# A change to a kernel

A Trainium2 kernel in raw Bass. Each change is traced through the code before it is run; then its result is given, and at the end why.

## The inputs

From the reference program:

~~~python
kernel_name = 'mk_gnn_ffn_d1_gnn_r8_9b7e7c'
~~~

The reference program's inputs, by name, type and shape:

~~~text
x: float32 [1250, 768]
src: int32 [21250]
dst: int32 [21250]
L0_gnn_W1: float32 [1024, 768]
L0_gnn_att_src1: float32 [8, 128]
L0_gnn_att_dst1: float32 [8, 128]
L0_gnn_b1: float32 [1024]
L0_gnn_W2: float32 [768, 1024]
L0_gnn_att_src2: float32 [1, 768]
L0_gnn_att_dst2: float32 [1, 768]
L0_gnn_b2: float32 [768]
L0_ffn_fc1_w: float32 [384, 768]
L0_ffn_fc1_b: float32 [384]
L0_ffn_fc2_w: float32 [768, 384]
L0_ffn_fc2_b: float32 [768]
L0_ffn_gate_pair: float32 [6, 2, 768]
L0_ffn_atom_in_w: float32 [5, 384, 768]
L0_ffn_atom_in_b: float32 [5, 384]
L0_ffn_atom_out_w: float32 [5, 768, 384]
L0_ffn_atom_out_b: float32 [5, 768]
L0_ffn_balance_bias: float32 [6, 2]
~~~

## The kernel

This version passes the check below. Parts that the changes do not touch are left out, as marked.

~~~python
from contextlib import ExitStack
import concourse.bass as bass
from concourse import mybir
F32 = mybir.dt.float32
F32R = mybir.dt.float32r
F16 = mybir.dt.float16
I32 = mybir.dt.int32
ACT = mybir.ActivationFunctionType
ALU = mybir.AluOpType
RMAX = bass.bass_isa.ReduceOp.max
N, D = 1250, 768
H, C = 8, 128
HC = H * C
FH = 384
NE = 21250
NP = 125
NT = N // NP
NG = NT // 2
# ... lines 19 to 23 left out
NW = NT * SUB
# ... lines 25 to 30 left out
KD, KC, KF = D // 128, HC // 128, FH // 128
HALF = D // 2
NCLS, NATOM = 6, 5
TOK = 32
QW = D // 4
UNIT0, PIECE = 256, 128
UNITS = [range(0, 8), range(8, NATOM * KF)]
SLOPE = 0.2
EPS = 1e-16
# ... lines 40 to 45 stand in the diff
ROWT = FUSED - 1
ROWN = ROWT * NP
WH = HC + 2 * H
THIRDS = ((6, 0, 352), (7, 352, 704), (5, 704, WH))
# ... lines 50 to 61 left out
def ds(start, size):
    return bass.ds(start, size)
def alone(engine):
    engine.nop(nofuse=True)
def freed(engine, semaphore, value):
    if not (isinstance(value, int) and value <= 0):
        engine.wait_ge(semaphore, value)
# ... lines 69 to 74 stand in the diff
    return 2 if (i, j) == (NG - 1, 1) else 6
def gnn_ffn_kernel(nc, x, src_cols, dst_cols, dst_rows, W1, W1T, as1T, ad1T, b1c, W2, W2T, as2T, ad2T,
                   b2, fc1T, fc1b, fc2T, fc2b, gate_pair, atom_inT, atom_inb, atom_outT, atom_outb,
                   balance, out):
# ... lines 79 to 81 left out
    rden_d = nc.dram_tensor("reciprocal_scratch", (H, N), F32).ap()
    ctx = ExitStack()
    with ctx:
        def sb(name, shape, dt=F32, where=ctx):
            return where.enter_context(nc.sbuf_tensor(name, shape, dt))
        def sem(name):
            return ctx.enter_context(nc.semaphore(name))
        ident = sb("ident", [128, 128])
        zeros16 = sb("zeros16", [NP, 128], F16)
        att1 = sb("att1", [C, 2, H])
        att2 = sb("att2", [128, 2, KD])
        attz = sb("attz", [C, H, 2 * H])
        watt1 = sb("watt1", [128, KD, 2 * H])
        watt2 = sb("watt2", [128, KC, 2])
        nad1 = sb("nad1", [NP, H, NT])
        nad2 = sb("nad2", [NP, NT])
        b1_sb = sb("b1_sb", [C, H])
# ... lines 99 to 104 left out
        w1n_sb = sb("w1n_sb", [C, H, D], F32, w_ctx)
# ... lines 106 to 122 left out
        w2_sb = sb("w2_sb", [128, KC, D + 2], F32, w_ctx)
        w_ctx.close()
        w2_lo = sb("w2_lo", [128, KC, D + 2], F32R)
# ... lines 126 to 129 left out
        h1Tt_lo = [sb(f"h1Tt_lo{p}", [C, H, NP], F32R, lo_ctx) for p in range(2)]
        rdT = [sb(f"rdT{p}", [C, H, NP], F32, lo_ctx) for p in range(2)]
# ... lines 132 to 201 left out
        p3 = ExitStack()
        asb = [sb("asb0", [128, 2, N], F32, p3), None]
        L = [sb(f"L{r}", [NP, N], F32, p3) for r in range(4)]
        asb[1] = sb("asb1", [128, 2, N], F32, p3)
        nadh = [sb(f"nadh{q}", [NP, NT], F32, p3) for q in range(2)]
        mx = [sb(f"mx{q}", [NP, NT], F32, p3) for q in range(2)]
# ... lines 208 to 218 stand in the diff
        p4 = ExitStack()
        w2_ctx = ExitStack()
        w2_hi = sb("w2_hi", [128, KC, D + 2], F32R, w2_ctx)
        w2_ctx.close()
# ... lines 223 to 227 left out
        h1Tt_hi = [sb(f"h1Tt_hi{p}", [C, H, NP], F32R, hi_ctx) for p in range(2)]
# ... lines 229 to 266 left out
        bank = [ctx.enter_context(nc.psum_tensor(f"bank{b}", [128, 512], F32)) for b in range(8)]
# ... lines 268 to 270 left out
        ffn_in, bias_in, edges_in = sem("ffn_in"), sem("bias_in"), sem("edges_in")
# ... lines 272 to 291 left out
        nmr_ready, asb_first = sem("nmr_ready"), sem("asb_first")
        as1c_out, row1_full, row1_out = sem("as1c_out"), sem("row1_full"), sem("row1_out")
        head_first = sem("head_first")
        head_in = [sem(f"head_in{q}") for q in range(2)]
# ... lines 296 to 302 stand in the diff
        row_full, row_out = sem("row_full"), sem("row_out")
        lct_in, bo_in, t5_high = sem("lct_in"), sem("bo_in"), sem("t5_high")
        stt5, max5, nm5_ready, exp5 = sem("stt5"), sem("max5"), sem("nm5_ready"), sem("exp5")
        t5_full, t5_evac, y_full, y_evac = sem("t5_full"), sem("t5_evac"), sem("y_full"), sem("y_evac")
        dn5_done, rden5_done, agg5 = sem("dn5_done"), sem("rden5_done"), sem("agg5")
        x5_in, xb_done = sem("x5_in"), sem("xb_done")
# ... lines 309 to 326 left out
        def _(sp):
# ... lines 328 to 356 left out
            sp.dma_start(b1_sb[:, :], b1c).then_inc(bias_in, 16)
            sp.dma_start(fc1b_sb[:, :], fc1b).then_inc(bias_in, 16)
# ... lines 359 to 364 left out
            def load_features(q, h):
                for a, b in ROWS:
                    sp.dma_start(h1s[q][a:b, :, :], h1_d[:, ds(h * C, C)].rearrange("(s p) c -> p s c", p=NP)[a:b, :, :]
                                 ).then_inc(head_in[q], 16)
            def load_logits(q, h):
                row = row_d[ds(h, 1), :, :].rearrange("a b n -> a (b n)")
                sp.dma_start(asb[q][:, :, :].rearrange("p b n -> p (b n)"), row.to_broadcast([128, 2 * N])
# ... lines 372 to 374 left out
            sp.dma_start(asb[0][:, :, 0:ROWN], row_d[0:1, :, 0:ROWN].to_broadcast([128, 2, ROWN])
# ... lines 376 to 381 left out
            for a, b in ROWS:
                sp.dma_start(h1s[0][a:b, 0:8, :], h1_d[0:FIRST, 0:C].rearrange("(s p) c -> p s c", p=NP)[a:b, :, :]
                             ).then_inc(head_first, 16)
            sp.wait_ge(h1_stored[0], TWO * NG)
            for a, b in ROWS:
                sp.dma_start(h1s[0][a:b, 8, :], h1_d[FIRST:FIRST + NP, 0:C][a:b, :]).then_inc(head_first, 16)
# ... lines 388 to 392 left out
            sp.wait_ge(rows_stored, 32)
            sp.wait_ge(xt_full, NT)
            load_logits(1, 1)
            load_features(1, 1)
# ... lines 397 to 427 stand in the diff
            def lc_load(n):
                if n > 0:
                    sp.wait_ge(max5, n)
# ... lines 431 to 439 left out
            def load_atom(s):
                which, a = atoms[s]
                if s >= 3:
                    sp.wait_ge(atom_used, s - 2)
                sp.dma_start(atom_w[s % 3][:, :].rearrange("p (k n) -> p k n", k=KD if s < NATOM else KF),
# ... lines 445 to 451 stand in the diff
            lc_load(2)
            sp.dma_start(b2_sb[:, :], b2.to_broadcast([128, D])).then_inc(bias_in, 16)
            sp.dma_start(fc2b_sb[:, :], fc2b.to_broadcast([128, D])).then_inc(bias_in, 16)
# ... lines 455 to 463 left out
            for r, rows in enumerate(([r for _, r in ATOM_SRC], [l for l, _ in ATOM_SRC])):
                for n in range(0, NCLS):
                    sp.dma_start(bo[n:n + 1, r, :], atom_outb[rows[n]:rows[n] + 1, :]).then_inc(bo_in, 16)
# ... lines 467 to 499 left out
        def _(pool):
            pool.memset(ident[:, :], 0.0).then_inc(consts_made, 1)
            pool.wait_ge(consts_made, 1)
            pool.affine_select(out=ident[:, :], in_=ident[:, :], compare_op=ALU.not_equal, fill=1.0,
# ... lines 504 to 519 left out
            def scale_by_sums(t):
                p = t % 2
                pool.wait_ge(sq_ready, t)
                pool.tensor_scalar(var[p][:, :], mv[p][:, 1:2], 1.0 / D, LN_EPS, ALU.mult, ALU.add).then_inc(rstd_ready, 1)
                pool.wait_ge(rstd_ready, 2 * t)
                pool.tensor_tensor(rstd[:, t:t + 1], var[p][:, :], powers[:, 0:1], ALU.pow).then_inc(rstd_ready, 1)
                if t not in CENTRED:
                    pool.wait_ge(rstd_ready, 2 * t + 1)
                    pool.wait_ge(xn_ready, 1)
                    pool.tensor_scalar(nmr[p][:, :], stats[p][:, 0, 0:1], rstd[:, t:t + 1], None, ALU.mult
# ... lines 530 to 544 left out
            def add_bias(n):
                pool.wait_ge(x5_in, TWO * (n + 1))
                pool.tensor_tensor(x5[:, :], x5[:, :], b2_sb[0:NP, :], ALU.add).then_inc(xb_done, 1)
            def start_out(n):
# ... lines 549 to 551 left out
                pool.tensor_tensor(x2f[j][:, :], x2[j][:, :], fc2b_sb[0:NP, :], ALU.add).then_inc(x2f_done[j], 1)
# ... lines 553 to 564 left out
            pool.wait_ge(agg_done, NG * H)
# ... lines 566 to 568 left out
            pool.wait_ge(bias_in, 16 * 4)
# ... lines 570 to 578 left out
        def _(act):
# ... lines 580 to 587 left out
            act.dma_start(w1n_sb[:, :, :], W1.rearrange("(h c) d -> c h d", c=C)).then_inc(w1n_in, 16)
            def normalise(t):
# ... lines 590 to 592 left out
                act.activation(xn[p][:, :], xin[p][:, :], ACT.Identity, bias=nmr[p][:, 0:1],
                               scale=rstd[:, t:t + 1]).then_inc(xn_ready, 1)
# ... lines 595 to 609 left out
            def log_counts(t):
                act.wait_ge(cnt_full, t + 1)
                freed(act, lc_stored[t % 2], TWO * (t // 2))
                for b in range(3):
                    c0, c1 = b * 2 * GW, min((b + 1) * 2 * GW, SUB * GW)
                    last = act.activation(LCw[t % 2][:, c0:c1], bank[b][0:NP, 0:c1 - c0], ACT.Ln,
                                          bias=tiny[:, 0:1], scale=2.0)
                last.then_inc(ln_done, 1)
            def features_out(t):
# ... lines 619 to 621 left out
                scale = 1.0
                if t in CENTRED:
                    act.wait_ge(rstd_ready, 2 * t + 1)
                    scale = rstd[:, t:t + 1]
# ... lines 626 to 628 left out
                for b, c0, c1 in pieces:
                    c1 = min(c1, HC)
                    c = act.activation(h1st[t % 2][:, c0:c1], bank[b][0:NP, 0:c1 - c0], ACT.Copy, scale=scale)
                    if c0 != pieces[-1][1]:
                        c.then_inc(h1_piece, 1)
                if 0 < t < FUSED:
                    freed(act, rows_full, t - 1)
                    freed(act, col_done, t - 1)
                    c = act.activation(cols[t % 2][:, :], bank[5][0:NP, LOGIT0:LOGIT0 + 2 * H], ACT.Copy, scale=scale)
                c.then_inc(h1_out, 1)
            def centre_first():
                act.wait_ge(stat_step, 3)
                act.activation(xn[0][:, :], xin[0][:, :], ACT.Identity, bias=nmr[0][:, 0:1], scale=1.0).then_inc(xn_ready, 1)
            def means(t):
# ... lines 643 to 646 left out
                act.activation(xn[p][:, :], xin[p][:, :], ACT.Identity, bias=0.0, scale=1.0,
                               accum_out=mv[p][:, 0:1]).then_inc(mean_step, 1)
                act.wait_ge(mean_step, 2 * t - 1)
                act.activation(stats[p][:, 0, 0:1], mv[p][:, 0:1], ACT.Copy, scale=-1.0 / D).then_inc(mean_step, 1)
                act.wait_ge(mean_step, 2 * t)
            def centre(t):
                p = t % 2
                act.activation(xn[p][:, :], xin[p][:, :], ACT.Identity, bias=stats[p][:, 0, 0:1], scale=1.0
# ... lines 655 to 658 left out
            def squares(t):
                p = t % 2
                freed(act, rstd_ready, 2 * t - 4)
                act.activation(xn[p][:, :], xin[p][:, :], ACT.Square, bias=stats[p][:, 0, 0:1], scale=1.0,
# ... lines 663 to 673 left out
            for k in range(KD):
                act.wait_ge(w1_in[k // 2], 16)
                act.copy(w1_hi[:, k, 0:HC], w1_sb[:, k, 0:HC]).then_inc(w1_hi_done, 1)
# ... lines 677 to 710 left out
            def exp(hh, k, first=False, last=False):
                if last:
                    return
                q, g, n, h = at(hh, k, 0)
                act.wait_ge(nm_ready, n + 1)
                for j in range(2):
                    r, t = (2 * k + j) % 4, 2 * g + j
                    e = act.activation(L[r][:, :], L[r][:, :], ACT.Exp, bias=nm[q][:, t:t + 1], scale=1.0,
                                       accum_out=den[q][:, t:t + 1])
                e.then_inc(exp_done, 1)
            def evac(hh, k, first=False, last=False):
                lag = 1
                if (first and k < lag) or (last and k - lag >= 2 * NG):
                    return
                q, g, n, h = at(hh, k, lag)
                for b in range(5):
                    act.wait_ge(tb_full, NG * n + b + 1)
                    if b == 0 and not (first and k - lag < 2):
                        act.wait_ge(agg_done, n + -1)
# ... lines 730 to 735 stand in the diff
                    return
                q, g, n, h = at(hh, k, lag)
                if first and k == lag:
                    for p in range(2):
                        act.wait_ge(h1_stored[p], TWO * NG)
                    act.wait_ge(rows_stored, 32)
                act.wait_ge(agg_done, n + 1)
                act.copy(hT[:, ds(h, 1), g * GW:(g + 1) * GW].rearrange("c h n -> c (h n)"),
                         bank[2 + (k - lag) % 2][:, 0:GW]).then_inc(agg_out, 1)
# ... lines 745 to 750 stand in the diff
                if k == 1:
                    features_out(NT - 1)
                    store_h1(NT - 1)
            with act.Fori(1, H // 2) as hh:
                for k in range(2 * NG):
                    step(hh, k)
            step(H // 2 - 1, 2 * NG, last=True)
# ... lines 758 to 761 left out
            def w2_higher(ks):
                for k in ks:
                    act.copy(w2_hi[:, k, :], w2_sb[:, k, :]).then_inc(w2_hi_done, 1)
            def finish(p, i):
                act.wait_ge(scaled, 2 * i + (p + 1))
                for h in range(H):
                    part = hT[:, h:h + 1, ds((2 * i + p) * NP, NP)].rearrange("c h n -> c (h n)")
                    r = act.activation(part, part, ACT.Relu, bias=b1_sb[:, h:h + 1], scale=1.0)
                r.then_inc(relu_done, 1)
            def tile_of_hT(p, i):
                freed(act, h2_full, 2 * i + (p - 1))
                act.wait_ge(relu_done, 2 * i + (p + 1))
                alone(act)
                act.copy(h1Tt_hi[p][:, :, :], hT[:, :, ds((2 * i + p) * NP, NP)]).then_inc(tile_ready, 1)
            def h2_out(p, i):
                act.wait_ge(h2_full, 2 * i + (p + 1))
                for b in range(2):
# ... lines 779 to 793 stand in the diff
            act.wait_ge(agg_out, NG * H)
            act.wait_ge(agg_done, NG * H)
            with act.Fori(0, NG - 1) as i:
                for p in range(2):
                    finish(p, i + 1)
                    h2_out(p, i)
                    tile_of_hT(p, i + 1)
            def exp_5(n):
                j = n % 2
                act.wait_ge(nm5_ready, n + 1)
                act.activation(L5[j][:, :], L5[j][:, :], ACT.Exp, bias=nm5[:, j:j + 1], scale=1.0,
                               accum_out=den5[:, j:j + 1]).then_inc(exp5, 1)
            def evac_5(i, first=False):
                for b in range(5):
# ... lines 808 to 810 left out
                    act.copy(PT5_hi[:, 2 * b:2 * b + 2, :],
                             bank[T5BANK[i][b]][0:NP, 0:2 * GW].rearrange("p (s n) -> p s n", s=2)).then_inc(t5_high, 1)
            def ffn_5(i, tokens=False):
                for c in range(3):
                    act.wait_ge(y_full, 3 * i + c + 1)
                    act.copy(yT[:, 2 * c:2 * c + 2, :, :], bank[YBANK[c]][:, 0:2 * GW]
                             .rearrange("p (k j n) -> p k j n", k=2, j=2)).then_inc(y_evac, 1)
                if tokens:
                    act.wait_ge(y_evac, 3)
                    act.copy(tokT[:, :, :], yT[:, :, 0, 0:TOK]).then_inc(tokT_done, 1)
                for m in range(KF):
                    if m != 1:
                        act.wait_ge(hid_full, 2 * i + 1 + m // 2)
                    g = act.activation(gT[:, m, :], bank[6 + m // 2][:, (m % 2) * GW:(m % 2 + 1) * GW], ACT.Gelu,
                                       bias=fc1b_sb[:, m:m + 1], scale=1.0)
                    if m > 0:
                        g.then_inc(gelu_done, 1)
            def units_out(part):
                for c in range(0, len(UNITS[part]), 4):
                    rows, at0 = TOK * min(4, len(UNITS[part]) - c), c // 4 * PIECE
                    last = act.copy(pre[0:rows, at0:at0 + PIECE], bank[7][0:rows, UNIT0 + at0:UNIT0 + at0 + PIECE])
                last.then_inc(pre_done, 1)
            def hidden_of_atoms(part):
                act.wait_ge(units_turned, part + 1)
                for c, u in enumerate(UNITS[part]):
                    at0 = TOK * (c % 4)
                    g = act.activation(hid[:, u, :], bank[c // 4][:, at0:at0 + NCLS], ACT.Gelu,
                                       bias=atom_b[:, u:u + 1], scale=1.0)
# ... lines 839 to 871 left out
        def _(pe):
            def keep_busy(count):
                for _ in range(count):
                    pe.transpose(bank[3][:, 0:128], ident[:, :], ident[:, :])
            def spans_turned():
# ... lines 877 to 879 left out
                pe.transpose(bank[2][0:2 * NW, 0:NS], vv[:, :], ident[0:NS, 0:NS]).then_inc(span_turned, 1)
                keep_busy(8)
                pe.wait_ge(span_step, 7)
                pe.transpose(bank[2][0:1, 128:128 + 2 * NW], vm[:, :], ident[0:2 * NW, 0:2 * NW]
                             ).then_inc(span_turned, 1)
            def end_of(hot, odd):
                return hot[:, ds(2 * odd, 1), :, ds(odd, 1)].rearrange("p q n j -> p (q n j)")
# ... lines 887 to 958 left out
            def products(t, parts=(0, 1, 2), pieces=None, count=None):
# ... lines 960 to 964 left out
                for part, (rows, weights) in enumerate(((xT_hi, w1_hi), (xT_hi, w1_lo), (xT_lo, w1_hi))):
# ... lines 966 to 969 left out
                    for b, c0, c1 in pieces or (THIRDS if t < FUSED else HALVES):
# ... lines 971 to 976 left out
                        for k in range(KD):
                            if t == 1 and b == 6 and part < 2:
                                pe.wait_ge((w1_hi_done, w1_lo_done)[part], k + 1)
# ... lines 980 to 1030 left out
            for k in range(KD):
                mm = pe.transpose(bank[5][:, 256 + 2 * H * k:256 + 2 * H * (k + 1)], wrow1[:, k * 128:(k + 1) * 128],
                                  ident[0:2 * H, 0:2 * H])
# ... lines 1034 to 1055 left out
            def turn_bank(hh, k, b, first=False, last=False):
                lag = 1
                if (first and k < lag) or (last and k - lag >= 2 * NG):
                    return
                q, g, n, h = at(hh, k, lag)
                if b == 0:
                    pe.wait_ge(exp_done, n + 1)
                if first and k == lag and b == 3:
                    pe.wait_ge(row1_out, 1)
                if first and k == lag + 1 and b == 2:
                    pe.wait_ge(h1_out, NT)
                if b == 0 and not (first and k == lag):
                    pe.wait_ge(tb_evac, NG * n)
                if first and b == 4:
                    if k == lag:
# ... lines 1071 to 1073 left out
                for s in range(2):
                    for j in range(2):
                        mm = pe.transpose(bank[turned_bank(first, k - lag, b)][0:NP, (2 * s + j) * NP:(2 * s + j + 1) * NP],
                                          L[(2 * (k - lag) + j) % 4][:, (2 * b + s) * NP:(2 * b + s + 1) * NP],
                                          ident[0:NP, 0:NP])
                mm.then_inc(tb_full, 1)
            def aggregate(hh, k, b, first=False, last=False):
                lag = 2
                if (first and k < lag) or (last and k - lag >= 2 * NG):
                    return
                q, g, n, h = at(hh, k, lag)
                if b == 0:
                    pe.wait_ge(tb_evac, NG * n + NG)
                    if first and k == lag:
# ... lines 1088 to 1090 left out
                    if not (first and k - lag < 2):
                        pe.wait_ge(agg_out, n + -1)
                if first and k == lag and b == 4:
                    pe.wait_ge(head_in[q], TWO * (hh + 1))
                for s in range(2 * b, 2 * b + 2):
                    mm = pe.matmul(bank[2 + (k - lag) % 2][:, 0:GW], h1s[q][:, s, :], PT[(k - lag) % 2][:, s, :],
# ... lines 1097 to 1105 stand in the diff
            for k in range(2 * NG):
                if k == 6:
                    pe.wait_ge(w2n_in, 16 * KD)
                    pe.wait_ge(att_in, 16 * 2)
# ... lines 1110 to 1115 left out
                if k == 8:
                    pe.wait_ge(tb_evac, NG * (k - 1))
                    for c in range(KC):
                        mm = pe.transpose(bank[5][:, 2 * c:2 * (c + 1)], wrow2[:, c * 128:(c + 1) * 128],
                                          ident[0:2, 0:2])
                    mm.then_inc(wattp, 1)
                step(0, k, first=True)
                if k == 1:
                    products(NT - 1, parts=(2,))
            with pe.Fori(1, H // 2) as hh:
                for k in range(2 * NG):
# ... lines 1127 to 1132 stand in the diff
                freed(pe, h2a_done, 2 * i + (p - 1))
                freed(pe, h2b_done, 2 * i + (p - 1))
                for part, (rows, weights, split) in enumerate(((h1Tt_hi, w2_hi, w2_hi_done), (h1Tt_hi, w2_lo, w2_lo_done),
                                                               (h1Tt_lo, w2_hi, None))):
                    if part == 2:
                        pe.wait_ge(tile_lo_done, 2 * i + (p + 1))
                    for k in range(KC):
                        if part < 2 and p == 0 and isinstance(i, int) and i == 0:
                            pe.wait_ge(split, k + 1)
                        for b, (c0, w) in enumerate(((0, HALF), (HALF, HALF + 2))):
                            mm = pe.matmul(bank[2 * p + b][0:NP, 0:w], rows[p][:, k, :], weights[:, k, c0:c0 + w],
                                           start=(part == 0 and k == 0), stop=(part == 2 and k == KC - 1))
                mm.then_inc(h2_full, 1)
            def spread_logits(p, i):
                pe.wait_ge(h2b_done, 2 * i + (p + 1))
                freed(pe, row_out, 2 * i + (p - 1))
                pe.transpose(bank[4 + p][0:NP, 0:NP], as2c[p][:, 0:1].to_broadcast([NP, NP]), ident[0:NP, 0:NP]
# ... lines 1150 to 1154 left out
            def second_tiles(i):
                second_features(0, i)
                spread_logits(1, i - 1 if isinstance(i, int) else i + -1)
# ... lines 1158 to 1162 left out
            pe.wait_ge(relu_done, NT)
            for k in range(KC):
                mm = pe.matmul(bank[6][0:NP, 0:GW], watt2[:, k, 0:1].to_broadcast([128, NP]), hT[:, k, N - GW:N],
                               start=(k == 0), stop=(k == KC - 1))
# ... lines 1167 to 1171 left out
            def turn_5(i, b):
# ... lines 1173 to 1187 left out
                for s in range(2):
                    for j in range(2):
                        mm = pe.transpose(bank[T5BANK[i][b]][0:NP, (2 * s + j) * NP:(2 * s + j + 1) * NP],
                                          L5[j][:, (2 * b + s) * NP:(2 * b + s + 1) * NP], ident[0:NP, 0:NP])
                mm.then_inc(t5_full, 1)
            def turn_units(part):
                pe.wait_ge(pre_done, part + 1)
                for c in range(0, len(UNITS[part]), 4):
                    rows, at0 = TOK * min(4, len(UNITS[part]) - c), c // 4 * PIECE
                    mm = pe.transpose(bank[c // 4][:, 0:rows], pre[0:rows, at0:at0 + PIECE],
                                      ident[0:rows, 0:rows])
                mm.then_inc(units_turned, 1)
            TERMS = {"hh": (PT5_hi, h2_hi), "hl": (PT5_hi, h2_lo), "lh": (PT5_lo, h2_hi)}
            def add_5(i, j, b, term, sources):
                rows, features = TERMS[term]
                for s in sources:
                    if j == 0 and b == 0 and s % 2 == 0 and term != "hl":
                        pe.wait_ge(t5_high if term == "hh" else t5_evac, 5 * i + s // 2 + 1)
                    mm = pe.matmul(bank[2 + 2 * j + b][0:NP, 0:HALF], rows[:, s, j * NP:(j + 1) * NP],
# ... lines 1207 to 1253 left out
            def atom_units(part):
# ... lines 1255 to 1267 left out
                mm.then_inc(atom_used, (2, NATOM - 2)[part])
# ... lines 1269 to 1335 left out
        def _(dve):
            def first_statistics():
# ... lines 1338 to 1345 left out
                dve.tensor_scalar(nmr[0][:, :], mv[0][:, 0:1], -1.0, None, ALU.mult).then_inc(stat_step, 1)
                dve.tensor_scalar(var[0][:, :], mv[0][:, 1:2], LN_EPS, None, ALU.add).then_inc(stat_step, 1)
# ... lines 1348 to 1376 left out
            dve.tensor_scalar(qa[:, :], srcf[:, :], 1.0 / GW, 0.5 / GW - 0.5, ALU.mult, ALU.add).then_inc(edge_step, 1)
            dve.wait_ge(edge_step, 2)
            dve.tensor_scalar(qb[:, :], qa[:, :], 1.5 * 2.0 ** 23, None, ALU.add).then_inc(edge_step, 1)
            dve.wait_ge(edge_step, 3)
            dve.tensor_scalar(qc[:, :], qb[:, :], -1.5 * 2.0 ** 23, None, ALU.add).then_inc(edge_step, 1)
# ... lines 1382 to 1391 left out
            first, last = bank[2][0:1, 128:128 + NW], bank[2][0:1, 128 + NW:128 + 2 * NW]
# ... lines 1393 to 1419 left out
            def local_rows(t):
                dve.tensor_scalar(g16[t % 2][:, :], gcol[:, :], -float(t * SUB * NP), None, ALU.add).then_inc(g16_set, 1)
# ... lines 1422 to 1447 left out
            def mend(t):
                dve.wait_ge(ln_done, t + 1)
                v = LCw[t % 2][:, :]
                dve.scalar_tensor_tensor(v, v, 1e30, v, ALU.mult, ALU.min).then_inc(lc_done, 1)
            def first_column_out():
# ... lines 1453 to 1455 left out
                dve.tensor_scalar(nad1[:, :, 0], bank[5][0:NP, LOGIT0 + H:LOGIT0 + 2 * H], rstd[:, 0:1], SLOPE - 1.0,
                                  ALU.mult, ALU.mult).then_inc(col_done, 1)
            def column_scaled(t):
                dve.wait_ge(h1_out, t + 1)
                dve.tensor_scalar(nad1[:, :, t], cols[t % 2][:, H:2 * H], SLOPE - 1.0, None, ALU.mult).then_inc(col_done, 1)
            def rows_of(t):
# ... lines 1462 to 1464 left out
                dve.tensor_scalar(rows1[:, 1, t * NP:(t + 1) * NP], turned, SLOPE, None, ALU.mult).then_inc(rows_out, 1)
# ... lines 1466 to 1482 left out
            def logit_columns_out(t):
# ... lines 1484 to 1487 left out
                dve.tensor_scalar(nad1[:, :, t], bank[5][0:NP, c0 + H:c0 + 2 * H], SLOPE - 1.0, None, ALU.mult
                                  ).then_inc(logit_done, 1)
            def row_last(j):
                dve.wait_ge(row1_full, j + 1)
                spread_tiles = ((ROWT, NP), (FUSED, 0)) if j == 0 else ((NT - 1, 0),)
                for t, c0 in spread_tiles:
                    dve.tensor_copy(asb[0][0:NP, 0, t * NP:(t + 1) * NP], bank[3 + j][0:NP, c0:c0 + NP])
                    r = dve.tensor_scalar(asb[0][0:NP, 1, t * NP:(t + 1) * NP], bank[3 + j][0:NP, c0:c0 + NP], SLOPE, None,
                                          ALU.mult)
# ... lines 1497 to 1502 left out
            def watt2_out():
                dve.wait_ge(wattp, 4)
                both = bank[5][:, 0:2 * KC].rearrange("p (k c) -> p k c", k=KC)
# ... lines 1506 to 1576 left out
            for j in range(2):
                row_last(j)
            dve.wait_ge(row1_out, 2)
            dve.wait_ge(logit_done, NT - FUSED)
# ... lines 1581 to 1596 stand in the diff
                q, g, n, h = at(hh, k, 0)
                if g == 0:
                    if first and k == 0:
                        dve.wait_ge(asb_first, 16)
                    else:
                        dve.wait_ge(asb_in[q], 16 * (hh + q))
                    dve.tensor_copy(nadh[q][:, :], nad1[:, ds(h, 1), :].rearrange("p h t -> p (h t)")
                                    ).then_inc(nadh_done, 1)
                    dve.wait_ge(nadh_done, h + 1)
                for j in range(2):
# ... lines 1607 to 1611 left out
                    dve.scalar_tensor_tensor(L[r][:, :], asb[q][0:NP, 1, :], nadh[q][:, t:t + 1], asb[q][0:NP, 0, :],
                                             ALU.add, ALU.max).then_inc(stt_done, 1)
                reciprocals(hh, k, first=first)
                for j in range(2):
# ... lines 1616 to 1620 left out
                    dve.tensor_tensor_reduce(out=L[r][:, :], in0=L[r][:, :], in1=LC[:, t, :], scale=1.0,
                                             scalar=-3e38, op0=ALU.add, op1=ALU.max,
                                             accum_out=mx[q][:, t:t + 1]).then_inc(max_done, 1)
                dve.wait_ge(max_done, 2 * n + 2)
                dve.tensor_scalar(nm[q][:, 2 * g:2 * g + 2], mx[q][:, 2 * g:2 * g + 2], FLOOR, -1.0,
                                  ALU.max, ALU.mult).then_inc(nm_ready, 1)
            def step(hh, k, **at_end):
                logits(hh, k, **at_end)
                if at_end.get("first") and k == 6:
                    wrow2_out()
                if at_end.get("first") and k == 8:
# ... lines 1632 to 1639 left out
                    step(hh, k)
            def w2_lower(ks):
                for k in ks:
                    dve.wait_ge(w2_hi_done, k + 1)
                    dve.tensor_tensor(w2_lo[:, k, :], w2_sb[:, k, :], w2_hi[:, k, :].bitcast(F32), ALU.subtract
                                      ).then_inc(w2_lo_done, 1)
            def scale(p, i):
# ... lines 1647 to 1658 stand in the diff
                t = 2 * i + p
                dve.wait_ge(h2a_done, t + 1)
                last = bank[2 * p + 1]
                dve.tensor_copy(as2c[p][:, :], last[0:NP, HALF:HALF + 1])
                dve.tensor_scalar(nad2[:, ds(t, 1)], last[0:NP, HALF + 1:HALF + 2], SLOPE - 1.0, None, ALU.mult)
                for b in range(2):
                    c = slice(b * HALF, (b + 1) * HALF)
                    s = dve.tensor_tensor(h2_lo[:, ds(t, 1), c].rearrange("p t n -> p (t n)"), bank[2 * p + b][0:NP, 0:HALF],
                                          h2_hi[:, ds(t, 1), c].rearrange("p t n -> p (t n)").bitcast(F32), ALU.subtract)
                s.then_inc(h2b_done, 1)
            def row_of(source, count, start, width):
                dve.wait_ge(row_full, count)
                dve.tensor_copy(asb2[:, 0, ds(start, width)], source[0:NP, 0:width])
                dve.tensor_scalar(asb2[:, 1, ds(start, width)], source[0:NP, 0:width], SLOPE, None, ALU.mult
# ... lines 1673 to 1675 left out
            def tile_lower(p, i):
                dve.wait_ge(tile_ready, 2 * i + (p + 1))
                dve.tensor_tensor(h1Tt_lo[p][:, :, :], hT[:, :, ds((2 * i + p) * NP, NP)],
# ... lines 1679 to 1681 left out
            scale(0, 1)
            h2_out(0, 0)
            tile_lower(0, 1)
            scale(1, 1)
# ... lines 1686 to 1688 left out
            with dve.Fori(1, NG - 1) as i:
                scale(0, i + 1)
# ... lines 1691 to 1693 left out
                scale(1, i + 1)
# ... lines 1695 to 1705 left out
            def reciprocals_5(i):
                dve.wait_ge(exp5, 2 * i + 2)
                dve.tensor_scalar(dn5[:, :], den5[:, :], EPS, None, ALU.add).then_inc(dn5_done, 1)
                dve.wait_ge(dn5_done, i + 1)
                dve.reciprocal(rden5[:, :], dn5[:, :]).then_inc(rden5_done, 1)
            def logits_5(n):
# ... lines 1712 to 1715 left out
                dve.scalar_tensor_tensor(L5[j][:, :], asb2[:, 1, :], nad2[:, n:n + 1], asb2[:, 0, :],
                                         ALU.add, ALU.max).then_inc(stt5, 1)
# ... lines 1718 to 1720 left out
                dve.tensor_tensor_reduce(out=L5[j][:, :], in0=L5[j][:, :], in1=LCt[:, :], scale=1.0,
                                         scalar=-3e38, op0=ALU.add, op1=ALU.max,
                                         accum_out=mx5[:, j:j + 1]).then_inc(max5, 1)
                dve.wait_ge(max5, n + 1)
                dve.tensor_scalar(nm5[:, j:j + 1], mx5[:, j:j + 1], FLOOR, -1.0, ALU.max, ALU.mult).then_inc(nm5_ready, 1)
            def norm_5(i, j, first=False):
# ... lines 1727 to 1732 left out
                for b in range(2):
                    c = slice(b * HALF, (b + 1) * HALF)
                    s = dve.scalar_tensor_tensor(x2[j][:, c], bank[2 + 2 * j + b][0:NP, 0:HALF], rden5[:, j:j + 1],
                                                 x5[:, c], ALU.mult, ALU.add)
# ... lines 1737 to 1745 left out
                dve.tensor_scalar(var5[j][:, :], mv5[j][:, 1:2], LN_EPS, None, ALU.add).then_inc(ln_step, 1)
# ... lines 1747 to 1749 left out
                dve.tensor_scalar(y5[j][:, :], x2[j][:, :], mv5[j][:, 0:1], rstd5[j][:, 0:1],
                                  ALU.subtract, ALU.mult).then_inc(y_ready, 1)
# ... lines 1752 to 1904 left out
~~~

## The check

Each version is built for the chip and then run in the instruction-level simulator with its race detector on. The run must end, and the outputs must be finite and agree with the reference within bounds. A version can fail by a data race, a semaphore race, a deadlock, NaN or inf, wrong values, a read of memory that it has not written, or a refusal by the build. The simulator fills memory that was never written with NaN and refuses most reads of bytes that still belong to an earlier tile.

## Change 1, to the kernel above

~~~diff
--- before.py
+++ after.py
@@ -40,6 +40,7 @@
 LN_EPS = 1e-5
 NORM_EPS = 1e-12
 FLOOR = -1e29
+LATE = 6
 FIRST = 8 * NP
 FUSED = NT - 2
 CENTRED = range(0, FUSED)
@@ -69,6 +70,16 @@
 def at(hh, k, lag):
     kk = k - lag
     return (kk // NG) % 2, kk % NG, 2 * NG * hh + kk, 2 * hh + kk // NG
+def batch(hh, k, first):
+    if k == NG:
+        return 3 * hh, 2 * hh, 0, 0, NT
+    if k == NG + LATE // 2:
+        return 3 * hh + 1, 2 * hh + 1, 1, 0, LATE
+    if k == 0 and not first:
+        return 3 * hh + -1, 2 * hh + -1, 1, LATE, NT
+    if k == 2 * NG:
+        return 3 * hh + 2, 2 * hh + 1, 1, LATE, NT
+    return None
 def turned_bank(first, step, b):
     return (FIRST_TBANK if first and step == 0 else TBANK)[b]
 def down_bank(i, j):
@@ -208,11 +219,13 @@
         nm = [sb(f"nm{q}", [NP, NT], F32, p3) for q in range(2)]
         den = [sb(f"den{q}", [NP, NT], F32, p3) for q in range(2)]
         dn = [sb(f"dn{q}", [NP, NT], F32, p3) for q in range(2)]
-        rden = sb("rden", [NP, H, NT], F32, p3)
+        rden = [sb(f"rden{q}", [NP, NT], F32, p3) for q in range(2)]
         h1s = [sb(f"h1s{q}", [NP, NT, C], F32, p3) for q in range(2)]
-        pad2 = sb("pad2", [128, H * (NP + 3) - (H - 2) * NT], F32, p3)
+        rrow = sb("rrow", [NT, H, NP + 3], F32, p3)
+        rlast = sb("rlast", [NT - LATE, H // 2, NP + 3], F32, p3)
         wrow2 = sb("wrow2", [2, HC], F32, p3)
-        pad3 = sb("pad3", [128, 4064], F32, p3)
+        rdA = [sb(f"rdA{p}", [C, H, NP], F32, p3) for p in range(2)]
+        pad3 = sb("pad3", [128, 4064 - 2 * H * NP - 512], F32, p3)
         PT = [sb(f"PT{s}", [NP, NT, GW], F32, p3) for s in range(2)]
         hT = sb("hT", [C, H, N], F32, p3)
         p3.close()
@@ -296,7 +309,8 @@
         asb_in = [sem(f"asb_in{q}") for q in range(2)]
         nadh_done, stt_done, max_done, nm_ready = (sem(n) for n in ("nadh_done", "stt_done", "max_done", "nm_ready"))
         exp_done, tb_full, tb_evac, agg_done = (sem(n) for n in ("exp_done", "tb_full", "tb_evac", "agg_done"))
-        dn_done, rden_ready = sem("dn_done"), sem("rden_ready")
+        dn_done, rden_ready, rden_turned, rden_rows = (
+            sem(n) for n in ("dn_done", "rden_ready", "rden_turned", "rden_rows"))
         agg_out, rden_stored, scaled, relu_done = (sem(n) for n in ("agg_out", "rden_stored", "scaled", "relu_done"))
         rd_in = [sem(f"rd_in{p}") for p in range(2)]
         tile_ready, h2_full, h2a_done, h2b_done = (sem(n) for n in ("tile_ready", "h2_full", "h2a_done", "h2b_done"))
@@ -397,31 +411,43 @@
             sp.wait_ge(wattp, 1)
             for k in range(KD):
                 load_w2n(k)
-            def store_reciprocals(h, q):
-                sp.wait_ge(rden_ready, h + 1)
-                sp.dma_start(rden_d[ds(h, 1), :].rearrange("a (t n) -> n (a t)", t=NT), rden[:, ds(h, 1), :].rearrange("p a t -> p (a t)"),
-                             allow_slow_non_contiguous=True).then_inc(rden_stored, 16)
+            def store_reciprocals(m, h, rows, t0, t1):
+                sp.wait_ge(rden_rows, m + 1)
+                sp.dma_start(rden_d[ds(h, 1), t0 * NP:t1 * NP].rearrange("a (t n) -> (a t) n", t=t1 - t0),
+                             rows.rearrange("t a n -> t (a n)")).then_inc(rden_stored, 16)
+            def store_even(hh):
+                store_reciprocals(3 * hh, 2 * hh, rrow[:, ds(2 * hh, 1), 0:NP], 0, NT)
+            def store_odd_first(hh):
+                store_reciprocals(3 * hh + 1, 2 * hh + 1, rrow[0:LATE, ds(2 * hh + 1, 1), 0:NP], 0, LATE)
+            def store_odd_last(hh):
+                store_reciprocals(3 * hh + 2, 2 * hh + 1, rlast[:, ds(hh, 1), 0:NP], LATE, NT)
             with sp.Fori(0, H // 2 - 1) as hh:
                 for q in range(2):
+                    if q == 1:
+                        store_odd_first(hh)
                     sp.wait_ge(stt_done, NT * (2 * hh + q) + NT)
                     load_logits(q, 2 * hh + q + 2)
-                    store_reciprocals(2 * hh + q, q)
+                    (store_even, store_odd_last)[q](hh)
                     sp.wait_ge(agg_done, NG * (2 * hh + q) + NG)
                     load_features(q, 2 * hh + q + 2)
             sp.wait_ge(wattp, 3)
             sp.dma_start(w2_sb[:, :, 0:D], W2T.rearrange("(k p) n -> p k n", p=128)).then_inc(w2_in, 16)
             def load_reciprocals(t):
-                if t >= 2:
+                if t >= 4:
                     sp.wait_ge(scaled, t - 1)
-                sp.dma_start(rdT[t % 2][:, :, :], rden_d.rearrange("(a h) n -> a h n", a=1)[:, :, t * NP:(t + 1) * NP]
+                to = (rdA if t < 2 else rdT)[t % 2]
+                sp.dma_start(to[:, :, :], rden_d.rearrange("(a h) n -> a h n", a=1)[:, :, t * NP:(t + 1) * NP]
                              .to_broadcast([C, H, NP])).then_inc(rd_in[t % 2], 16)
-            for h in range(H - 2, H):
-                store_reciprocals(h, h % 2)
-            sp.wait_ge(max_done, NT * H)
-            sp.wait_ge(rden_stored, 16 * H)
+            store_even(H // 2 - 1)
+            store_odd_first(H // 2 - 1)
+            sp.wait_ge(rden_stored, 16 * (3 * H // 2 - 1))
             for t in range(2):
                 load_reciprocals(t)
-            sp.wait_ge(agg_done, NG * H)
+            store_odd_last(H // 2 - 1)
+            sp.wait_ge(max_done, NT * H)
+            sp.wait_ge(rden_stored, 16 * (3 * H // 2))
+            for t in range(2, 4):
+                load_reciprocals(t)
             sp.wait_ge(agg_out, NG * H)
             for p in range(2):
                 sp.wait_ge(lc_stored[p], TWO * NG)
@@ -445,7 +471,7 @@
                              which[a].rearrange("(k p) n -> p k n", p=128)).then_inc(atom_in_sem[s % 3], 16)
             lc_load(0)
             sp.dma_start(atom_b[:, :], atom_inb).then_inc(cls_in, 16)
-            for t in range(2, NT):
+            for t in range(4, NT):
                 load_reciprocals(t)
             lc_load(1)
             sp.wait_ge(h2_full, NT)
@@ -730,6 +756,16 @@
                     act.copy(PT[(k - lag) % 2][:, 2 * b:2 * b + 2, :],
                              bank[turned_bank(first, k - lag, b)][0:NP, 0:2 * GW].rearrange("p (s n) -> p s n", s=2)
                              ).then_inc(tb_evac, 1)
+            def rows_out_of(hh, k, first=False, last=False):
+                b = batch(hh, k, first)
+                if b is None:
+                    return
+                m, h, q, t0, t1 = b
+                act.wait_ge(rden_turned, m + 1)
+                to = rlast[:, ds(hh if k else hh + -1, 1), 0:NP] if (t0, t1) == (LATE, NT) else None
+                if to is None:
+                    to = rrow[t0:t1, ds(h, 1), 0:NP]
+                act.copy(to.rearrange("t a n -> t (a n)"), bank[4][0:t1 - t0, 0:NP]).then_inc(rden_rows, 1)
             def sums_out(hh, k, first=False, last=False):
                 lag = 3
                 if (first and k < lag) or (last and k - lag >= 2 * NG):
@@ -745,6 +781,7 @@
             def step(hh, k, **at_end):
                 evac(hh, k, **at_end)
                 exp(hh, k, **at_end)
+                rows_out_of(hh, k, **at_end)
                 sums_out(hh, k, **at_end)
             for k in range(2 * NG):
                 step(0, k, first=True)
@@ -779,15 +816,13 @@
                     c = act.copy(h2_hi[:, ds(2 * i + p, 1), b * HALF:(b + 1) * HALF].rearrange("p t n -> p (t n)"),
                                  bank[2 * p + b][0:NP, 0:HALF])
                 c.then_inc(h2a_done, 1)
-            w2_higher(range(0, KC // 2))
+            tile_of_hT(0, 0)
+            w2_higher(range(0, 2))
             step(H // 2 - 1, 2 * NG + 1, last=True)
-            w2_higher(range(KC // 2, KC))
-            act.wait_ge(bias_in, 16 * 2)
-            finish(0, 0)
-            tile_of_hT(0, 0)
+            w2_higher(range(2, KC - 2))
+            tile_of_hT(1, 0)
+            w2_higher(range(KC - 2, KC))
             step(H // 2 - 1, 2 * NG + 2, last=True)
-            finish(1, 0)
-            tile_of_hT(1, 0)
             act.wait_ge(max_done, NT * H)
             for p in range(2):
                 act.wait_ge(lc_stored[p], TWO * NG)
@@ -1097,9 +1132,19 @@
                                    start=(s == 0), stop=(s == NT - 1))
                 if b == 4:
                     mm.then_inc(agg_done, 1)
+            def turn_reciprocals(hh, k, first=False, last=False):
+                b = batch(hh, k, first)
+                if b is None:
+                    return
+                m, h, q, t0, t1 = b
+                pe.wait_ge(rden_ready, m + 1)
+                if not (first and k == NG):
+                    pe.wait_ge(rden_rows, m)
+                pe.transpose(bank[4][0:t1 - t0, 0:NP], rden[q][:, t0:t1], ident[0:NP, 0:NP]).then_inc(rden_turned, 1)
             def step(hh, k, **at_end):
                 for b in range(5):
                     turn_bank(hh, k, b, **at_end)
+                turn_reciprocals(hh, k, **at_end)
                 for b in range(5):
                     aggregate(hh, k, b, **at_end)
             pe.wait_ge(ln_done, NT)
@@ -1127,6 +1172,7 @@
                     step(hh, k)
             for k in range(2 * NG, 2 * NG + 2):
                 step(H // 2 - 1, k, last=True)
+            pe.wait_ge(rden_rows, 3 * H // 2)
             pe.wait_ge(tb_evac, NG * NG * H)
             def second_features(p, i):
                 pe.wait_ge(tile_ready, 2 * i + (p + 1))
@@ -1581,16 +1627,14 @@
             dve.wait_ge(cnt_full, NT)
             dve.wait_ge(xt_full, NT)
             def reciprocals(hh, k, first=False, last=False):
-                lag = 1
-                if (first and k < lag) or (last and k - lag >= 2 * NG):
+                b = batch(hh, k, first)
+                if b is None:
                     return
-                q, g, n, h = at(hh, k, lag)
-                if g < NG - 1:
-                    return
-                dve.wait_ge(exp_done, n + 1)
-                dve.tensor_scalar(dn[q][:, :], den[q][:, :], EPS, None, ALU.add).then_inc(dn_done, 1)
-                dve.wait_ge(dn_done, h + 1)
-                dve.reciprocal(rden[:, ds(h, 1), :].rearrange("p a t -> p (a t)"), dn[q][:, :]).then_inc(rden_ready, 1)
+                m, h, q, t0, t1 = b
+                dve.wait_ge(exp_done, NG * h + t1 // 2)
+                dve.tensor_scalar(dn[q][:, t0:t1], den[q][:, t0:t1], EPS, None, ALU.add).then_inc(dn_done, 1)
+                dve.wait_ge(dn_done, m + 1)
+                dve.reciprocal(rden[q][:, t0:t1], dn[q][:, t0:t1]).then_inc(rden_ready, 1)
             def logits(hh, k, first=False, last=False):
                 if last:
                     return
@@ -1647,12 +1691,20 @@
                 dve.wait_ge(rd_in[p], 16 * i + 16)
                 dve.wait_ge(agg_out, NG * (H - 1) + 1 + i)
                 part = hT[:, :, ds((2 * i + p) * NP, NP)]
-                dve.tensor_tensor(part, part, rdT[p][:, :, :], ALU.mult).then_inc(scaled, 1)
+                by = rdA if isinstance(i, int) and i == 0 else rdT
+                dve.tensor_tensor(part, part, by[p][:, :, :], ALU.mult).then_inc(scaled, 1)
+            def finish(p):
+                dve.wait_ge(scaled, p + 1)
+                for h in range(H):
+                    part = hT[:, h, p * NP:(p + 1) * NP]
+                    r = dve.tensor_scalar(part, part, b1_sb[:, h:h + 1], 0.0, ALU.add, ALU.max)
+                r.then_inc(relu_done, 1)
             reciprocals(H // 2 - 1, 2 * NG, last=True)
-            w2_lower(range(0, KC - 2))
-            scale(0, 0)
-            w2_lower(range(KC - 2, KC))
-            scale(1, 0)
+            dve.wait_ge(bias_in, 16 * 2)
+            for p in range(2):
+                scale(p, 0)
+                finish(p)
+            w2_lower(range(0, KC))
             for p in range(2):
                 dve.wait_ge(lc_stored[p], TWO * NG)
             def h2_out(p, i):
~~~

### Trace

**Step 1, the hunks in order.**
- Constants: `LATE = 6`. `batch` maps (hh, k) to (m, h, q, t0, t1).
- p3 memory: `rden` becomes two [125, 10] tiles. `rrow`, `rlast` and `rdA[0..1]` are new. `pad2` goes and `pad3` shrinks.
- Semaphores: `rden_turned` and `rden_rows` are new.
- SP: stores come from `rrow`/`rlast`. Loads t=0,1 go to `rdA`, and t=2,3 are issued before the late `for t in range(4, NT)`. The `scaled` gate moves from t>=2 to t>=4.
- ACT: `rows_out_of` copies bank 4. `finish(0/1, 0)` and the wait on `bias_in` go. `tile_of_hT(0/1, 0)` moves earlier and `w2_higher` is split anew.
- PE: `turn_reciprocals` writes bank 4, and a wait `rden_rows >= 12` is added.
- DVE: reciprocals per batch, `scale` reads `rdA` for i=0, a new `finish(p)`, `w2_lower` last.

**Step 2, batch indices.** NT=10, NG=5, H=8. With hh=0, k=5 gives m=0, h=0, tiles 0..10, and k=8 gives m=1, h=1, tiles 0..6. With hh=1, k=0 gives m=2, h=1, tiles 6..10, then k=5 gives m=3. With hh=3, k=5, 8 and 10 give m=9, 10 and 11. The twelve batches run in order, and `3 * H // 2` is 12. The `exp_done` waits are 5, 8, 10, 15, ..., 40. Exp k=7 raises the count to 8, after tiles 4 and 5 of head 1, so t1=6 is covered. The numbers agree.

**Step 3, does DVE overwrite `rden[q]` before PE has turned it?** Batch 3 rewrites `rden[0]` after `exp_done >= 15`. ACT passes `rden_turned >= 1` in its step k=5, before the later exps, so batch 0 has been turned. For `rden[1]`, the columns 0:6 and 6:10 are disjoint, and each range returns ten steps later behind the same chain. For `den[q]`, the next exp waits on a `nm_ready` that DVE raises after its read. Ordered.

**Step 4, does the PE/ACT/DVE ring close on itself?** At step k, DVE needs exps up to k-1, which ACT issued in step k-1. PE then waits on `rden_ready >= m+1` and `rden_rows >= m`; the latter comes from an earlier ACT step. ACT waits on `rden_turned` in step k, and PE's `turn_bank` before it needs only ACT step k-1. The order of waits contains no cycle.

**Step 5, bank 4.** Between batches, `pe.wait_ge(rden_rows, m)` frees it, and before `spread_logits` `pe.wait_ge(rden_rows, 3 * H // 2)` does. The aggregates use banks 2 and 3. `TBANK` and the bank of the `wrow2` product at k=6 are left out, so a clash there cannot be judged. The operands are legal: fp32 SBUF into PSUM, then an ACT read of PSUM at partition 0.

**Step 6, memory sums.** Old: 80 + 964 + 1024 + 4064 floats. New: 20 + 1024 + 512 + 1024 + 2000 + 1552 = 6132, and the old sum is also 6132. Space does not grow apart from alignment. Every row of `rrow`/`rlast` that is stored has been written: `rrow` odd rows 0:6 and even rows 0:10, and `rlast[:, hh]` by the copy at (hh+1, k=0) or (3, 10). SP reads them after `rden_rows >= m+1`. The buffers below `w2_hi` are asb0 and L0 to L2. ACT's step 10 evac waits for item 39 to be turned, which releases them. Where `h1Tt_hi` lies is partly left out.

**Step 7, DRAM scratch.** Eleven stores precede `rden_stored >= 176`: three for each of three hh, plus m=9 and m=10. That count needs all eleven in full. Loads t=0,1 read columns 0..249 of all heads, and head 7's columns 0..749 are in m=10. The twelfth store writes columns 750 onwards, which is disjoint. Loads t=2,3 follow `rden_stored >= 192`. The data are safe.

**Step 8, the load semaphore.** Two loads target `rd_in[0]`: t=0 into `rdA[0]` and t=2 into `rdT[0]`, each +16. DVE waits `rd_in[p] >= 16 * i + 16`, which is 16 for `scale(0, 0)`. Can t=2 be in flight before t=0 has landed? The old text had `if t >= 2: sp.wait_ge(scaled, t - 1)`, so t=2 was issued after `scaled >= 1`, hence after DVE had passed its wait for 16. Now the gate begins at t=4.

The SP waits between the two issues are these:
- `rden_rows >= 12`, from ACT step 10, which precedes `tile_of_hT(0, 0)`.
- `max_done >= 80`, from DVE before `scale`.
- `rden_stored >= 192`, which counts the stores only.

None depends on `rd_in` or `scaled`. So t=0 and t=2 may both be in flight on one semaphore while the wait for 16 stands. The t=1 and t=3 pair on `rd_in[1]` has the same shape.

**Step 9, does issuing both on SP's queue order them?** The Trainium skill's DMA page says completion is not FIFO per issuing engine. It also says two in-flight DMAs on one semaphore let a wait pass before the earlier has landed, because the later one's engine increments fill the count. The landing of the twelfth store does not show that all of load t=0 has landed either. The separate destination `rdA` protects the bytes of the two transfers from each other, but not the count. DVE may read `rdA[0]` with part unlanded. The wait for 16 can be met by different increments.

**Step 10, later loads.** t=4 waits on `scaled >= 3`, so t=2 has been consumed and `rd_in[0]` passed 32. t=5 waits on `scaled >= 4`. Only the first two pairs are open.

**Step 11, `finish` on DVE.** `scaled >= p+1` precedes it, and `bias_in >= 32` covers `b1_sb`; b2 loads only after `h2_full >= 10`, so that wait is clean. Add then max 0 is the relu with bias. `relu_done` 1 and 2 come from DVE. ACT raises 3 and up only after it has waited for 2 in `tile_of_hT(1, 0)`. ACT's missing `bias_in` wait is carried by `relu_done`.

**Step 12, the tail order.** ACT's `tile_of_hT(0, 0)` needs `relu_done >= 1`, which needs `agg_out >= 36` and t=0. Item 35 leaves at ACT step 8, and SP needs only `rden_rows >= 11` for t=0. DVE's `w2_lower` waits on `w2_hi_done`, which ACT raises without needing it. No deadlock.

**Step 13, weighing.** The batch chain, scratch and scales hold. The fault shown by printed lines is the pair of loads sharing `rd_in[p]` without the `scaled` gate; it exists structurally on every run. A stale read of `rdA` would be its consequence, so the semaphore race ranks ahead of a data race. Bank 4 at k=6 stays unjudged. The forecast is that the detector will report a semaphore race on `rd_in`.

Verdict before the run: it fails with a semaphore race (chance of passing: 17 in 100).

### Result

The version failed with a semaphore race.

~~~text
SemaphoreRace: SP (I-281) increments semaphore 191:rd_in0 from 16 to 32 and is not ordered after DVE (I-9309)'s wait for it >= 16, which can be met by SP (I-275) (incremented it to 16) and also by this update: on hardware the wait may pass after either.
~~~

## Trying a fix

Steps 8 and 9 found it: SP's I-275 and I-281 are loads t=0 and t=2, both on `rd_in[0]`, and I-9309 is the DVE's wait for 16 in `scale(0, 0)`. Loads t=1 and t=3 share `rd_in[1]` in the same way.

~~~diff
--- before.py
+++ after.py
@@ -436,4 +436,6 @@
                 if t >= 4:
                     sp.wait_ge(scaled, t - 1)
+                elif t >= 2:
+                    sp.wait_ge(rd_in[t % 2], 16)
                 to = (rdA if t < 2 else rdT)[t % 2]
                 sp.dma_start(to[:, :, :], rden_d.rearrange("(a h) n -> a h n", a=1)[:, :, t * NP:(t + 1) * NP]
~~~

Loads t=2 and t=3 now start only after the full 16 of t=0 and t=1, so their increments come after those that the DVE's wait counts. The new wait depends on transfers already issued, so it closes no cycle, and no count changes. The early loads into `rdT` stay. The remaining risk is a later fault in left-out memory placement, around `rdA` or `h1Tt_hi`, that this stop hid. Chance of passing: 80 in 100.

The patched version passed the check.

The pass confirms that no later fault was hidden from the check; the patched version was not run on a chip. The patch cures the fault on both semaphores, since each later increment now follows the increments that the standing wait for 16 counts. It gives up the overlap of t=2 with t=0, and of t=3 with t=1 and, as SP waits in order, with t=0. Separate semaphores for the first pair would keep that overlap. The printed lines show no other place to mend.

## Why change 1 failed

Before the change, `scaled >= 1` held t=2 back until DVE had passed its wait for 16, and `scaled >= 2` did the same for t=3.

The deciding rule is in the message: another update can also meet the wait. An increment that a wait did not count is safe when it is ordered after that wait, or after the increments that the wait counted. The old gate gave the first order and the patch gives the second.

The Trainium skill's DMA page gives the chip side: two DMAs in flight on one semaphore can fill the count before the first has landed. A chip could then read stale parts of `rdA[0]` (not run).

The trace in hindsight. The forecast was right, for the right cause: step 8 decided it, and step 9 closed the escape through queue order.

Step 12 is false in "SP needs only `rden_rows >= 11` for t=0". SP must also have passed `rden_stored >= 176`, `wattp >= 3`, and in its loop `stt_done` up to 60 and `agg_done` up to 30. The finding of no deadlock is unaffected.

Step 5 rested on the left-out `TBANK` and `wrow2` bank, and step 6 partly on the left-out place of `h1Tt_hi`. The patch touches none of these places, so the pass answers those doubts for the check, not for the chip.

To carry over. When a change issues loads earlier by giving them new buffers, check, for each completion semaphore they share, that every increment which a wait does not count is still ordered after that wait or after the increments that it counts. Separate destinations protect the bytes, not the count.
